# Rework of the end of the stream: the last block handles its tail fields first, runs the top layers by quarters, and finishes through a hand-placed closing schedule, with smaller pools and index loads per block

A Trainium2 kernel in Tile, reviewed for correctness before it was run.

## The reference

~~~python
import numpy as np
import jax
import jax.numpy as jnp
def _softmax(x, axis=-1):
    return jax.nn.softmax(x, axis=axis)
def _gelu(x):
    return jax.nn.gelu(x, approximate=True)
def _silu(x):
    return jax.nn.silu(x)
def _sigmoid(x):
    return jax.nn.sigmoid(x)
def _layernorm(x, axis=-1, eps=1e-5):
    m = jnp.mean(x, axis=axis, keepdims=True)
    v = jnp.var(x, axis=axis, keepdims=True)
    return (x - m) / jnp.sqrt(v + eps)
def _scatter_add(tgt, idx, src, axis=0):
    return tgt.at[idx].add(src)
def _segment_sum(src, seg, n):
    return jax.ops.segment_sum(src, seg, n)
kernel_name = 'mk_rec_standalone_d1_rec_7086f9'
def setup_inputs(seed: int = 0):
    np.random.seed(seed)
    _w = jnp.asarray
    def _rec_inputs():
        import jax
        import jax.numpy as jnp
        _rk = jax.random.key(seed)
        r_batch_user = jnp.stack([jax.random.randint(jax.random.fold_in(jax.random.fold_in(_rk, 1), 0), (16384,), 18, 99999, jnp.int32), jax.random.randint(jax.random.fold_in(jax.random.fold_in(_rk, 1), 1), (16384,), 0, 99995, jnp.int32), jax.random.randint(jax.random.fold_in(jax.random.fold_in(_rk, 1), 2), (16384,), 0, 99985, jnp.int32), jax.random.randint(jax.random.fold_in(jax.random.fold_in(_rk, 1), 3), (16384,), 4, 99995, jnp.int32), jax.random.randint(jax.random.fold_in(jax.random.fold_in(_rk, 1), 4), (16384,), 6, 99990, jnp.int32), jax.random.randint(jax.random.fold_in(jax.random.fold_in(_rk, 1), 5), (16384,), 6, 100000, jnp.int32), jax.random.randint(jax.random.fold_in(jax.random.fold_in(_rk, 1), 6), (16384,), 12, 99990, jnp.int32), jax.random.randint(jax.random.fold_in(jax.random.fold_in(_rk, 1), 7), (16384,), 2, 99999, jnp.int32), jax.random.randint(jax.random.fold_in(jax.random.fold_in(_rk, 1), 8), (16384,), 1, 99986, jnp.int32), jax.random.randint(jax.random.fold_in(jax.random.fold_in(_rk, 1), 9), (16384,), 14, 99993, jnp.int32), jax.random.randint(jax.random.fold_in(jax.random.fold_in(_rk, 1), 10), (16384,), 13, 99999, jnp.int32), jax.random.randint(jax.random.fold_in(jax.random.fold_in(_rk, 1), 11), (16384,), 5, 99957, jnp.int32), jax.random.randint(jax.random.fold_in(jax.random.fold_in(_rk, 1), 12), (16384,), 1, 100001, jnp.int32), jax.random.randint(jax.random.fold_in(jax.random.fold_in(_rk, 1), 13), (16384,), 12, 99995, jnp.int32), jax.random.randint(jax.random.fold_in(jax.random.fold_in(_rk, 1), 14), (16384,), 13, 100001, jnp.int32), jax.random.randint(jax.random.fold_in(jax.random.fold_in(_rk, 1), 15), (16384,), 30, 99998, jnp.int32), jax.random.randint(jax.random.fold_in(jax.random.fold_in(_rk, 1), 16), (16384,), 18, 100001, jnp.int32), jax.random.randint(jax.random.fold_in(jax.random.fold_in(_rk, 1), 17), (16384,), 12, 100000, jnp.int32), jax.random.randint(jax.random.fold_in(jax.random.fold_in(_rk, 1), 18), (16384,), 1, 99997, jnp.int32), jax.random.randint(jax.random.fold_in(jax.random.fold_in(_rk, 1), 19), (16384,), 8, 100001, jnp.int32), jax.random.randint(jax.random.fold_in(jax.random.fold_in(_rk, 1), 20), (16384,), 12, 100000, jnp.int32), jax.random.randint(jax.random.fold_in(jax.random.fold_in(_rk, 1), 21), (16384,), 37, 99995, jnp.int32), jax.random.randint(jax.random.fold_in(jax.random.fold_in(_rk, 1), 22), (16384,), 7, 99989, jnp.int32), jax.random.randint(jax.random.fold_in(jax.random.fold_in(_rk, 1), 23), (16384,), 0, 100000, jnp.int32), jax.random.randint(jax.random.fold_in(jax.random.fold_in(_rk, 1), 24), (16384,), 9, 99998, jnp.int32), jax.random.randint(jax.random.fold_in(jax.random.fold_in(_rk, 1), 25), (16384,), 6, 99989, jnp.int32), jax.random.randint(jax.random.fold_in(jax.random.fold_in(_rk, 1), 26), (16384,), 5, 99998, jnp.int32), jax.random.randint(jax.random.fold_in(jax.random.fold_in(_rk, 1), 27), (16384,), 5, 99996, jnp.int32), jax.random.randint(jax.random.fold_in(jax.random.fold_in(_rk, 1), 28), (16384,), 6, 99984, jnp.int32), jax.random.randint(jax.random.fold_in(jax.random.fold_in(_rk, 1), 29), (16384,), 19, 99963, jnp.int32), jax.random.randint(jax.random.fold_in(jax.random.fold_in(_rk, 1), 30), (16384,), 3, 99967, jnp.int32), jax.random.randint(jax.random.fold_in(jax.random.fold_in(_rk, 1), 31), (16384,), 44, 99980, jnp.int32), jax.random.randint(jax.random.fold_in(jax.random.fold_in(_rk, 1), 32), (16384,), 6, 99998, jnp.int32), jax.random.randint(jax.random.fold_in(jax.random.fold_in(_rk, 1), 33), (16384,), 29, 99988, jnp.int32), jax.random.randint(jax.random.fold_in(jax.random.fold_in(_rk, 1), 34), (16384,), 52, 99996, jnp.int32), jax.random.randint(jax.random.fold_in(jax.random.fold_in(_rk, 1), 35), (16384,), 27, 100001, jnp.int32), jax.random.randint(jax.random.fold_in(jax.random.fold_in(_rk, 1), 36), (16384,), 0, 99997, jnp.int32), jax.random.randint(jax.random.fold_in(jax.random.fold_in(_rk, 1), 37), (16384,), 7, 99980, jnp.int32), jax.random.randint(jax.random.fold_in(jax.random.fold_in(_rk, 1), 38), (16384,), 9, 99998, jnp.int32), jax.random.randint(jax.random.fold_in(jax.random.fold_in(_rk, 1), 39), (16384,), 21, 99998, jnp.int32), jax.random.randint(jax.random.fold_in(jax.random.fold_in(_rk, 1), 40), (16384,), 0, 99994, jnp.int32), jax.random.randint(jax.random.fold_in(jax.random.fold_in(_rk, 1), 41), (16384,), 3, 99997, jnp.int32), jax.random.randint(jax.random.fold_in(jax.random.fold_in(_rk, 1), 42), (16384,), 8, 99991, jnp.int32), jax.random.randint(jax.random.fold_in(jax.random.fold_in(_rk, 1), 43), (16384,), 19, 99987, jnp.int32), jax.random.randint(jax.random.fold_in(jax.random.fold_in(_rk, 1), 44), (16384,), 20, 99994, jnp.int32), jax.random.randint(jax.random.fold_in(jax.random.fold_in(_rk, 1), 45), (16384,), 22, 99981, jnp.int32), jax.random.randint(jax.random.fold_in(jax.random.fold_in(_rk, 1), 46), (16384,), 12, 99991, jnp.int32), jax.random.randint(jax.random.fold_in(jax.random.fold_in(_rk, 1), 47), (16384,), 4, 99984, jnp.int32), jax.random.randint(jax.random.fold_in(jax.random.fold_in(_rk, 1), 48), (16384,), 20, 99995, jnp.int32), jax.random.randint(jax.random.fold_in(jax.random.fold_in(_rk, 1), 49), (16384,), 22, 100001, jnp.int32), jax.random.randint(jax.random.fold_in(jax.random.fold_in(_rk, 1), 50), (16384,), 2, 99996, jnp.int32), jax.random.randint(jax.random.fold_in(jax.random.fold_in(_rk, 1), 51), (16384,), 14, 99985, jnp.int32), jax.random.randint(jax.random.fold_in(jax.random.fold_in(_rk, 1), 52), (16384,), 4, 99996, jnp.int32), jax.random.randint(jax.random.fold_in(jax.random.fold_in(_rk, 1), 53), (16384,), 9, 99978, jnp.int32), jax.random.randint(jax.random.fold_in(jax.random.fold_in(_rk, 1), 54), (16384,), 7, 99994, jnp.int32), jax.random.randint(jax.random.fold_in(jax.random.fold_in(_rk, 1), 55), (16384,), 20, 99984, jnp.int32), jax.random.randint(jax.random.fold_in(jax.random.fold_in(_rk, 1), 56), (16384,), 23, 99994, jnp.int32), jax.random.randint(jax.random.fold_in(jax.random.fold_in(_rk, 1), 57), (16384,), 6, 99993, jnp.int32), jax.random.randint(jax.random.fold_in(jax.random.fold_in(_rk, 1), 58), (16384,), 22, 99991, jnp.int32), jax.random.randint(jax.random.fold_in(jax.random.fold_in(_rk, 1), 59), (16384,), 3, 99995, jnp.int32), jax.random.randint(jax.random.fold_in(jax.random.fold_in(_rk, 1), 60), (16384,), 9, 99988, jnp.int32), jax.random.randint(jax.random.fold_in(jax.random.fold_in(_rk, 1), 61), (16384,), 4, 99991, jnp.int32), jax.random.randint(jax.random.fold_in(jax.random.fold_in(_rk, 1), 62), (16384,), 13, 99992, jnp.int32), jax.random.randint(jax.random.fold_in(jax.random.fold_in(_rk, 1), 63), (16384,), 17, 99981, jnp.int32), jax.random.randint(jax.random.fold_in(jax.random.fold_in(_rk, 1), 64), (16384,), 5, 99997, jnp.int32), jax.random.randint(jax.random.fold_in(jax.random.fold_in(_rk, 1), 65), (16384,), 12, 99990, jnp.int32), jax.random.randint(jax.random.fold_in(jax.random.fold_in(_rk, 1), 66), (16384,), 46, 99984, jnp.int32), jax.random.randint(jax.random.fold_in(jax.random.fold_in(_rk, 1), 67), (16384,), 9, 99960, jnp.int32), jax.random.randint(jax.random.fold_in(jax.random.fold_in(_rk, 1), 68), (16384,), 26, 99988, jnp.int32)], axis=1)
        r_batch_label = jax.random.randint(jax.random.fold_in(_rk, 2), (16384, 1), 1, 99989, jnp.int32)
        return r_batch_user, r_batch_label
    r_batch_user, r_batch_label = _rec_inputs()
    def _L0_rec_setup():
        import jax, jax.numpy as jnp
        import numpy as np
        ITEM_NUM = 100000
        E = 96
        FG = [20, 20, 10, 10, 2, 2, 2, 1, 1, 1]
        F = sum(FG)
        G = len(FG)
        B = 8192
        EPS_DICE = 1e-09
        EPS_BN = 1e-05
        def _bn_eval(x, eps):
            return x * (1.0 / np.sqrt(1.0 + eps))
        def _dice(x, alpha, eps):
            p = jax.nn.sigmoid(_bn_eval(x, eps))
            return (alpha * (1.0 - p) + p) * x
        def _forward(batch_user, batch_label, emb, W1, b1, a1, W2, b2, W3, b3, Wf1, bf1, af1, Wf2, bf2, af2, Wf3, bf3, window):
            u = emb[batch_user]
            ql = emb[batch_label[:, 0]]
            q = jnp.broadcast_to(ql[:, None, :], u.shape)
            z = jnp.concatenate([q, u, q - u, q * u], axis=-1)
            h = _dice(z @ W1 + b1, a1, EPS_DICE)
            h = h @ W2 + b2
            att = h @ W3 + b3
            eff = (batch_user < ITEM_NUM)[..., None]
            pre = jnp.where(eff, u * att, 0.0)
            pooled = jnp.einsum('gf,bfe->bge', window, pre).reshape(u.shape[0], G * E)
            x = jnp.concatenate([pooled, ql], axis=-1)
            h = _dice(_bn_eval(x @ Wf1 + bf1, EPS_BN), af1, EPS_DICE)
            h = _dice(_bn_eval(h @ Wf2 + bf2, EPS_BN), af2, EPS_DICE)
            return h @ Wf3 + bf3
        key = jax.random.key(seed)
        k = jax.random.split(key, 16)
        def xav(kk, shape):
            return jax.random.normal(kk, shape, jnp.float32) * np.sqrt(2.0 / (shape[0] + shape[1]))
        emb = jax.random.normal(k[0], (ITEM_NUM + 1, E), jnp.float32) * 0.0001
        W1 = xav(k[1], (4 * E, 64))
        b1 = jnp.zeros((64,), jnp.float32)
        a1 = jax.random.uniform(k[2], (64,), jnp.float32)
        W2 = xav(k[3], (64, 16))
        b2 = jnp.zeros((16,), jnp.float32)
        W3 = xav(k[4], (16, 1))
        b3 = jnp.zeros((1,), jnp.float32)
        Wf1 = xav(k[5], ((G + 1) * E, 200))
        bf1 = jnp.zeros((200,), jnp.float32)
        af1 = jax.random.uniform(k[6], (200,), jnp.float32)
        Wf2 = xav(k[7], (200, 80))
        bf2 = jnp.zeros((80,), jnp.float32)
        af2 = jax.random.uniform(k[8], (80,), jnp.float32)
        Wf3 = xav(k[9], (80, 1))
        bf3 = jnp.zeros((1,), jnp.float32)
        wm = np.zeros((G, F), np.float32)
        s = 0
        for i, f in enumerate(FG):
            wm[i, s:s + f] = 1.0
            s += f
        window = jnp.asarray(wm)
        batch_user = jax.random.randint(k[10], (B, F), 0, ITEM_NUM + 1)
        batch_label = jax.random.randint(k[11], (B, 1), 0, ITEM_NUM)
        return dict(batch_user=batch_user, batch_label=batch_label, emb=emb, W1=W1, b1=b1, a1=a1, W2=W2, b2=b2, W3=W3, b3=b3, Wf1=Wf1, bf1=bf1, af1=af1, Wf2=Wf2, bf2=bf2, af2=af2, Wf3=Wf3, bf3=bf3, window=window)
    _L0_rec_all = _L0_rec_setup()
    _L0_rec_in = {k: v for k, v in _L0_rec_all.items() if k in ('emb', 'W1', 'b1', 'a1', 'W2', 'b2', 'W3', 'b3', 'Wf1', 'bf1', 'af1', 'Wf2', 'bf2', 'af2', 'Wf3', 'bf3', 'window', )}
    del _L0_rec_all
    return {
        "r_batch_user": r_batch_user,
        "r_batch_label": r_batch_label,
        "L0_rec_emb": _L0_rec_in["emb"],
        "L0_rec_W1": _L0_rec_in["W1"],
        "L0_rec_b1": _L0_rec_in["b1"],
        "L0_rec_a1": _L0_rec_in["a1"],
        "L0_rec_W2": _L0_rec_in["W2"],
        "L0_rec_b2": _L0_rec_in["b2"],
        "L0_rec_W3": _L0_rec_in["W3"],
        "L0_rec_b3": _L0_rec_in["b3"],
        "L0_rec_Wf1": _L0_rec_in["Wf1"],
        "L0_rec_bf1": _L0_rec_in["bf1"],
        "L0_rec_af1": _L0_rec_in["af1"],
        "L0_rec_Wf2": _L0_rec_in["Wf2"],
        "L0_rec_bf2": _L0_rec_in["bf2"],
        "L0_rec_af2": _L0_rec_in["af2"],
        "L0_rec_Wf3": _L0_rec_in["Wf3"],
        "L0_rec_bf3": _L0_rec_in["bf3"],
        "L0_rec_window": _L0_rec_in["window"],
    }
def reference(r_batch_user, r_batch_label, L0_rec_emb, L0_rec_W1, L0_rec_b1, L0_rec_a1, L0_rec_W2, L0_rec_b2, L0_rec_W3, L0_rec_b3, L0_rec_Wf1, L0_rec_bf1, L0_rec_af1, L0_rec_Wf2, L0_rec_bf2, L0_rec_af2, L0_rec_Wf3, L0_rec_bf3, L0_rec_window):
    import jax
    import jax.numpy as jnp
    def _L0_rec_ref(batch_user, batch_label, emb, W1, b1, a1, W2, b2, W3, b3, Wf1, bf1, af1, Wf2, bf2, af2, Wf3, bf3, window):
        import jax, jax.numpy as jnp
        import numpy as np
        ITEM_NUM = 100000
        E = 96
        FG = [20, 20, 10, 10, 2, 2, 2, 1, 1, 1]
        F = sum(FG)
        G = len(FG)
        B = 8192
        EPS_DICE = 1e-09
        EPS_BN = 1e-05
        def _bn_eval(x, eps):
            return x * (1.0 / np.sqrt(1.0 + eps))
        def _dice(x, alpha, eps):
            p = jax.nn.sigmoid(_bn_eval(x, eps))
            return (alpha * (1.0 - p) + p) * x
        def _forward(batch_user, batch_label, emb, W1, b1, a1, W2, b2, W3, b3, Wf1, bf1, af1, Wf2, bf2, af2, Wf3, bf3, window):
            u = emb[batch_user]
            ql = emb[batch_label[:, 0]]
            q = jnp.broadcast_to(ql[:, None, :], u.shape)
            z = jnp.concatenate([q, u, q - u, q * u], axis=-1)
            h = _dice(z @ W1 + b1, a1, EPS_DICE)
            h = h @ W2 + b2
            att = h @ W3 + b3
            eff = (batch_user < ITEM_NUM)[..., None]
            pre = jnp.where(eff, u * att, 0.0)
            pooled = jnp.einsum('gf,bfe->bge', window, pre).reshape(u.shape[0], G * E)
            x = jnp.concatenate([pooled, ql], axis=-1)
            h = _dice(_bn_eval(x @ Wf1 + bf1, EPS_BN), af1, EPS_DICE)
            h = _dice(_bn_eval(h @ Wf2 + bf2, EPS_BN), af2, EPS_DICE)
            return h @ Wf3 + bf3
        return _forward(batch_user, batch_label, emb, W1, b1, a1, W2, b2, W3, b3, Wf1, bf1, af1, Wf2, bf2, af2, Wf3, bf3, window)
    y = _L0_rec_ref(r_batch_user, r_batch_label, L0_rec_emb, L0_rec_W1, L0_rec_b1, L0_rec_a1, L0_rec_W2, L0_rec_b2, L0_rec_W3, L0_rec_b3, L0_rec_Wf1, L0_rec_bf1, L0_rec_af1, L0_rec_Wf2, L0_rec_bf2, L0_rec_af2, L0_rec_Wf3, L0_rec_bf3, L0_rec_window)
    return y
~~~

## The kernel before

This version passed the check below.

~~~python
from contextlib import ExitStack
import numpy as np
import concourse.bass as bass
import concourse.tile as tile
from concourse import mybir
from concourse._compat import with_exitstack
from concourse.masks import make_identity
F32 = mybir.dt.float32
I32 = mybir.dt.int32
AF = mybir.ActivationFunctionType
ALU = mybir.AluOpType
PSUM = bass.MemoryType.PSUM
P = 128
B, F, E, G = 16384, 69, 96, 10
ITEM_NUM = 100000
H1, H2 = 64, 16
D1, D2 = 200, 80
DH = D1 // 2
BLK = 512
NBLK = B // BLK
FM = 64
NTAIL = F - FM
NS = BLK // FM
NMAIN = BLK // NS
NCH = NMAIN + NTAIL
NQ = BLK // P
NT = NCH * 4
NCOL = NT + NQ
NPAIR = NBLK * NCH // 2
S_DICE = float(1.0 / np.sqrt(1.0 + 1e-9))
S_BN = float(1.0 / np.sqrt(1.0 + 1e-5))
POOL_LAG = 8
EARLY = 3 * NMAIN // 4
class Pack:
    def __init__(self, **shapes):
        self.places, self.width = {}, 0
        for name, (row, n, m) in shapes.items():
            self.places[name] = slice(row, row + n), slice(self.width, self.width + m)
            self.width += m
    def of(self, tile, name):
        p, c = self.places[name]
        return tile[p, c]
    def fill(self, **values):
        t = np.zeros((P, self.width), np.float32)
        for name, v in values.items():
            p, c = self.places[name]
            t[p, c] = v
        return t
NEAR = Pack(
    W1=(0, E, 4 * H1),
    b1=(E, 1, H1),
    a1=(0, P, 1),
    W2T=(0, H2, 2 * H1),
    W3=(0, H2, 1),
    b2=(0, H2, 1),
    b3=(0, P, 1),
    wtile=(0, P, 2 * G),
)
FAR = Pack(
    wrow=(0, E, NTAIL * G),
    Wf1=(0, E, (G + 1) * D1),
    Wf2=(0, DH, 2 * D2),
    Wf3=(0, D2, 1),
    bf1=(0, DH, 2),
    af1=(0, DH, 2),
    bf2=(0, D2, 1),
    af2=(0, D2, 1),
    bf3=(0, P, 1),
)
@with_exitstack
def rec_kernel(
    ctx: ExitStack,
    tc: tile.TileContext,
    idx: bass.AP,
    emb: bass.AP,
    rows: bass.AP,
    near: bass.AP,
    far: bass.AP,
    out: bass.AP,
):
    nc = tc.nc
    const = ctx.enter_context(tc.tile_pool(name="const", bufs=1))
    ipool = ctx.enter_context(tc.tile_pool(name="ipool", bufs=2))
    upool = ctx.enter_context(tc.tile_pool(name="upool", bufs=14))
    tpool = ctx.enter_context(tc.tile_pool(name="tpool", bufs=5))
    hpool = ctx.enter_context(tc.tile_pool(name="hpool", bufs=3))
    ypool = ctx.enter_context(tc.tile_pool(name="ypool", bufs=8))
    rpool = ctx.enter_context(tc.tile_pool(name="rpool", bufs=2))
    bpool = ctx.enter_context(tc.tile_pool(name="bpool", bufs=2))
    xpool = ctx.enter_context(tc.tile_pool(name="xpool", bufs=1))
    def by_field(ap):
        return ap.rearrange("e (s o) -> e s o", o=1).to_broadcast([ap.shape[0], NS, FM])
    def load_ids(n):
        t = ipool.tile([P, 2, NCOL], I32, tag="ids", name=f"ids{n}")
        nc.sync.dma_start(out=t.rearrange("p b n -> p (b n)"), in_=idx[n // 2])
        return {n: t[:, 0, :], n + 1: t[:, 1, :]}
    ids = load_ids(0)
    wn = const.tile([P, NEAR.width], F32, name="wn")
    nc.sync.dma_start(out=wn, in_=near)
    wf = const.tile([P, FAR.width], F32, name="wf")
    nc.scalar.dma_start(out=wf, in_=far)
    ident = const.tile([P, P], F32, name="ident")
    make_identity(nc, ident)
    w1 = NEAR.of(wn, "W1").rearrange("e (k h) -> e k h", h=H1)
    Cq = const.tile([E + 1, H1], F32, name="Cq")
    nc.vector.tensor_add(Cq[0:E, :], w1[:, 0, :], w1[:, 2, :])
    nc.vector.tensor_copy(Cq[E : E + 1], NEAR.of(wn, "b1"))
    Wp = w1[:, 3, :]
    As = [const.tile([P, NMAIN // 4, H1], F32, name=f"A{i}") for i in range(2)]
    nc.vector.tensor_sub(As[0][0:E, 0, :], w1[:, 1, :], w1[:, 2, :])
    nc.vector.tensor_copy(As[0][0:E, 1:, :], As[0][0:E, 0:1, :].to_broadcast([E, NMAIN // 4 - 1, H1]))
    nc.vector.tensor_copy(As[1][0:E], As[0][0:E])
    A = As[0][0:E, 0, :]
    uTs = [[const.tile([P, 512], F32, name=f"uT{v}_{i}") for i in range(3)] for v in range(4)]
    def ones():
        for i in range(3):
            for v in range(4):
                nc.vector.tensor_copy(
                    uTs[v][i][E:P, :].rearrange("e (s f) -> e s f", f=FM),
                    by_field(ident[E:P, E + v * NS : E + (v + 1) * NS]),
                )
    qTs = []
    for i in range(2):
        t = const.tile([E + 1, BLK], F32, name=f"qT{i}")
        nc.vector.memset(t[E : E + 1, :], 1.0)
        qTs.append(t)
    a1c = NEAR.of(wn, "a1")
    na1c = const.tile([P, 1], F32, name="na1c")
    nc.vector.tensor_scalar(na1c, a1c, -1.0, 1.0, ALU.mult, ALU.add)
    w3 = NEAR.of(wn, "W3")
    w3b = const.tile([H2, E], F32, name="w3b")
    nc.vector.tensor_copy(w3b, w3.to_broadcast([H2, E]))
    b2m = const.tile([H2, P], F32, name="b2m")
    nc.vector.tensor_copy(b2m, NEAR.of(wn, "b2").to_broadcast([H2, P]))
    v2 = const.tile([P, 32], F32, name="v2")
    nc.vector.memset(v2, 0.0)
    vrep = const.tile([P, E], F32, name="vrep")
    bb = const.tile([P, 1], F32, name="bb")
    R = NEAR.of(wn, "wtile")
    wr = FAR.of(wf, "wrow").rearrange("e (f g) -> e f g", g=G)
    wf1 = FAR.of(wf, "Wf1").rearrange("e (k n) -> e k n", n=D1)
    wf2 = FAR.of(wf, "Wf2").rearrange("e (k n) -> e k n", n=D2)
    wf3 = FAR.of(wf, "Wf3")
    bf1c = [FAR.of(wf, "bf1")[:, i : i + 1] for i in range(2)]
    af1c = [FAR.of(wf, "af1")[:, i : i + 1] for i in range(2)]
    bf2c = FAR.of(wf, "bf2")
    af2c = FAR.of(wf, "af2")
    bf3c = FAR.of(wf, "bf3")
    res = const.tile([P, NBLK * NQ], F32, name="res")
    def dice_weights(b, a, name):
        sb, sa, sna = (const.tile(list(b.shape), F32, name=f"{name}_{k}") for k in range(3))
        nc.vector.tensor_scalar_mul(sb, b, S_BN * S_DICE)
        nc.vector.tensor_scalar_mul(sa, a, S_BN)
        nc.vector.tensor_scalar(sna, a, -S_BN, S_BN, ALU.mult, ALU.add)
        return sb, sa, sna
    dice1 = [dice_weights(b, a, f"dice1_{i}") for i, (b, a) in enumerate(zip(bf1c, af1c))]
    dice2 = dice_weights(bf2c, af2c, "dice2")
    with tc.tile_pool(name="prep_ps", bufs=1, space=PSUM) as pps:
        pv = pps.tile([P, E], F32, name="pv")
        nc.tensor.matmul(pv, NEAR.of(wn, "W2T"), w3b, start=True, stop=True)
        nc.vector.tensor_copy(vrep, pv)
        for i in range(2):
            nc.vector.tensor_copy(v2[i * H1 : (i + 1) * H1, i : i + 1], pv[i * H1 : (i + 1) * H1, 0:1])
        pb = pps.tile([P, 1], F32, name="pb")
        nc.tensor.matmul(pb, b2m, w3, start=True, stop=True)
        nc.vector.tensor_add(bb, pb, NEAR.of(wn, "b3"))
    ps_tr = ctx.enter_context(tc.tile_pool(name="ps_tr", bufs=2, space=PSUM))
    ps_h = ctx.enter_context(tc.tile_pool(name="ps_h", bufs=2, space=PSUM))
    ps_x = ctx.enter_context(tc.tile_pool(name="ps_x", bufs=2, space=PSUM))
    ps_acc = ctx.enter_context(tc.tile_pool(name="ps_acc", bufs=1, space=PSUM))
    ps_m = ctx.enter_context(tc.tile_pool(name="ps_m", bufs=1, space=PSUM))
    V = const.tile([E, NTAIL, D1], F32, name="V")
    def tail_weights(f):
        nc.vector.tensor_scalar_mul(V[:, f, :], wf1[:, 0, :], wr[:, f, 0:1])
        for g in range(1, G):
            nc.vector.scalar_tensor_tensor(
                V[:, f, :], wf1[:, g, :], wr[:, f, g : g + 1], V[:, f, :], ALU.mult, ALU.add
            )
    def gather(table, dst, index):
        nc.gpsimd.indirect_dma_start(
            out=dst,
            out_offset=None,
            in_=table,
            in_offset=bass.IndirectOffsetOnAxis(ap=index, axis=0),
        )
    def chunk(c):
        n, k = divmod(c, NCH)
        if n == NBLK - 1 and k >= EARLY:
            k = NMAIN + k - EARLY if k < EARLY + NTAIL else k - NTAIL
        return n, k
    def head_gather(n):
        q = bpool.tile([P, NQ, E], F32, tag="q", name=f"q{n}")
        for k in range(NQ):
            gather(emb, q[:, k, :], ids[n][:, NT + k : NT + k + 1])
        return q
    def head_turn(n, q):
        pq = ps_x.tile([E, BLK], F32, tag="x", name=f"pq{n}")
        for k in range(NQ):
            nc.tensor.transpose(pq[:, k * P : (k + 1) * P], q[:, k, :], ident)
        nc.vector.tensor_copy(qTs[n % 2][0:E, 0:BLK], pq)
    def head_rows(n):
        for h in range(2):
            pc = ps_x.tile([P, NMAIN // 8, H1], F32, tag="x", name=f"pc{n}_{h}")
            for k in range(NMAIN // 8):
                x = (h * NMAIN // 8 + k) * 4 * NS
                nc.tensor.matmul(pc[E:P, k, :], qTs[n % 2][:, x : x + 4 * NS], Cq, start=True, stop=True)
            nc.scalar.copy(As[n % 2][E:P, h * NMAIN // 8 : (h + 1) * NMAIN // 8, :], pc[E:P])
    turns = [0] * 4
    def room(k):
        v = k % 4 if k < NMAIN else turns.index(min(turns))
        turns[v] += 1
        return uTs[v][turns[v] % len(uTs[v])]
    def fetch(i):
        u = upool.tile([P, 8, E], F32, tag="u", name=f"u{i}")
        uT = []
        quT = tpool.tile([E, 2, 512], F32, tag="quT", name=f"quT{i}")
        for j in range(2):
            n, k = chunk(2 * i + j)
            ptr = ps_tr.tile([E, 512], F32, tag="tr", name=f"ptr{i}_{j}")
            for t in range(4):
                gather(rows, u[:, 4 * j + t, :], ids[n][:, 4 * k + t : 4 * k + t + 1])
                nc.tensor.transpose(ptr[:, t * P : (t + 1) * P], u[:, 4 * j + t, :], ident)
            q = qTs[n % 2][0:E]
            if k < NMAIN:
                nc.vector.tensor_tensor(
                    quT[:, j, :].rearrange("e (s f) -> e s f", f=FM),
                    ptr.rearrange("e (s f) -> e s f", f=FM),
                    by_field(q[:, k * NS : (k + 1) * NS]),
                    ALU.mult,
                )
            else:
                nc.vector.tensor_tensor(quT[:, j, :], ptr, q[:, 0:BLK], ALU.mult)
            uT.append(room(k))
            nc.scalar.copy(uT[j][0:E], ptr)
        return u, uT, quT
    def hidden(i, uT, quT):
        ph = ps_h.tile([P, 512], F32, tag="h", name=f"ph{i}")
        places = [chunk(2 * i + j) for j in range(2)]
        sums = [ph[j * H1 : (j + 1) * H1, :] for j in range(2)]
        for (n, k), p in zip(places, sums):
            if k >= NMAIN:
                nc.tensor.matmul(p, Cq, qTs[n % 2], start=True, stop=False)
        for j, ((n, k), p) in enumerate(zip(places, sums)):
            if k < NMAIN:
                nc.tensor.matmul(p, As[n % 2][:, k // 4, :], uT[j], start=True, stop=False)
            else:
                nc.tensor.matmul(p, A, uT[j][0:E], start=False, stop=False)
        for j, p in enumerate(sums):
            nc.tensor.matmul(p, Wp, quT[:, j, :], start=False, stop=True)
        y = ypool.tile([P, 512], F32, tag="y", name=f"y{i}")
        nc.scalar.activation(y, ph, AF.Sigmoid, scale=S_DICE)
        nc.scalar.activation(y, y, AF.Identity, bias=a1c, scale=na1c)
        nc.vector.tensor_mul(y, ph, y)
        return y
    def attend_rows(b, ys):
        pr = ps_x.tile([P, 512], F32, tag="x", name=f"prow{b}")
        for k, y in enumerate(ys):
            nc.tensor.matmul(pr[32 * k : 32 * (k + 1), :], v2, y, start=True, stop=True)
        row = rpool.tile([P, 512], F32, tag="row", name=f"row{b}")
        nc.scalar.copy(row, pr)
        return row
    def attend_tail(i, j, y, uT):
        n, k = chunk(2 * i + j)
        pa = ps_x.tile([E, 512], F32, tag="x", name=f"pa{i}_{j}")
        nc.tensor.matmul(pa, vrep[j * H1 : (j + 1) * H1, :], y[j * H1 : (j + 1) * H1, :], start=True, stop=True)
        nc.vector.scalar_tensor_tensor(pres[n][:, k - NMAIN, :], pa, bb[0:E], uT[j][0:E], ALU.add, ALU.mult)
    def spread(b, row):
        pt = ps_x.tile([P, 4, 4, 32], F32, tag="x", name=f"patt{b}")
        for t in range(4):
            nc.tensor.transpose(pt[:, t].rearrange("p k j -> p (k j)"), row[:, t * P : (t + 1) * P], ident)
        rw = rpool.tile([P, 16, 2, 2 * G], F32, tag="rw", name=f"rw{b}")
        for j in range(2):
            nc.vector.scalar_tensor_tensor(
                rw[:, :, j, :],
                pt.rearrange("p t k j -> p (t k) j")[:, :, j : j + 1].to_broadcast([P, 16, 2 * G]),
                bb,
                R.rearrange("p (o g) -> p o g", o=1).to_broadcast([P, 16, 2 * G]),
                ALU.add,
                ALU.mult,
            )
        return rw
    def pool(i, u, rw):
        todo = [(j, *chunk(2 * i + j)) for j in range(2)]
        todo = [(j, n, k) for j, n, k in todo if k < NMAIN]
        if not todo:
            return
        pa = ps_acc.tile([E, 2, NS, G], F32, tag="acc", name=f"acc{i}")
        for j, n, k in todo:
            for t in range(4):
                nc.tensor.matmul(
                    pa[:, j, 2 * t : 2 * t + 2, :].rearrange("e n g -> e (n g)"),
                    u[:, 4 * j + t, :],
                    rw[:, 4 * t + i % 4, j, :],
                    start=True,
                    stop=True,
                )
        if len(todo) == 2:
            _, n, k = todo[0]
            nc.vector.tensor_copy(
                pooled[n][:, :, k * NS : (k + 2) * NS].rearrange("e g s -> e s g"),
                pa.rearrange("e j s g -> e (j s) g"),
            )
        else:
            j, n, k = todo[0]
            nc.vector.tensor_copy(
                pooled[n][:, :, k * NS : (k + 1) * NS].rearrange("e g s -> e s g"), pa[:, j]
            )
    def dice(x, g, p, b, weights):
        sb, sa, sna = weights
        nc.scalar.activation(g, p, AF.Sigmoid, bias=sb, scale=S_BN * S_DICE)
        nc.scalar.activation(g, g, AF.Identity, bias=sa, scale=sna)
        nc.vector.scalar_tensor_tensor(x, p, b, g, ALU.add, ALU.mult)
    KTOP = G + 1 + NTAIL
    def top1(n, cols, h, part, p1):
        if part == 0:
            p1 = ps_m.tile([DH, BLK], F32, tag="m", name=f"p1_{n}_{h}_{cols.start}")[:, cols]
        for k in range(part * KTOP // 4, (part + 1) * KTOP // 4):
            if k <= G:
                w, x = wf1[:, k], pooled[n][:, k, cols] if k < G else qTs[n % 2][0:E, cols]
            else:
                w, x = V[:, k - G - 1], pres[n][:, k - G - 1, cols]
            nc.tensor.matmul(p1, w[:, h * DH : (h + 1) * DH], x, start=(k == 0), stop=(k == KTOP - 1))
        if part < 3:
            return p1
        g1 = xpool.tile([DH, BLK], F32, tag="g1", name=f"g1_{n}_{h}_{cols.start}")[:, cols]
        dice(x1s[n][:, h, cols], g1, p1, bf1c[h], dice1[h])
    def top2(n, cols):
        x2 = xpool.tile([D2, BLK], F32, tag="x2", name=f"x2_{n}_{cols.start}")[:, cols]
        g2 = xpool.tile([DH, BLK], F32, tag="g1", name=f"g2_{n}_{cols.start}")[0:D2, cols]
        p2 = ps_m.tile([D2, BLK], F32, tag="m", name=f"p2_{n}_{cols.start}")[:, cols]
        for i in range(2):
            nc.tensor.matmul(p2, wf2[:, i, :], x1s[n][:, i, cols], start=(i == 0), stop=(i == 1))
        dice(x2, g2, p2, bf2c, dice2)
        return x2
    def top3(n, cols, x2):
        k0, k1 = cols.start // P, cols.stop // P
        p3 = ps_m.tile([P, k1 - k0], F32, tag="m", name=f"p3_{n}_{cols.start}")
        for k in range(k1 - k0):
            nc.tensor.matmul(p3[:, k : k + 1], x2[:, k * P : (k + 1) * P], wf3, start=True, stop=True)
        nc.vector.tensor_scalar(res[:, n * NQ + k0 : n * NQ + k1], p3, bf3c, None, ALU.add)
    def store():
        p4 = ps_m.tile([NBLK * NQ, P], F32, tag="m", name="p4")
        nc.tensor.transpose(p4, res, ident)
        r = xpool.tile([NBLK * NQ, P], F32, tag="g1", name="r")
        nc.vector.tensor_copy(r, p4)
        nc.sync.dma_start(out=out.rearrange("(m p) o -> m (p o)", p=P), in_=r)
    pooled, pres, x1s, x2s, qs, us, hs, ys, bands, rws, p1s = ({} for _ in range(11))
    def top_steps(n, cols):
        def half(h, part):
            if n not in x1s:
                x1s[n] = xpool.tile([DH, 2, BLK], F32, tag="x1", name=f"x1_{n}")
            p1s[n] = top1(n, cols, h, part, p1s.get(n))
        steps = [lambda h=h, part=part: half(h, part) for h in range(2) for part in range(4)]
        steps.append(lambda: x2s.__setitem__(n, top2(n, cols)))
        steps.append(lambda: top3(n, cols, x2s.pop(n)))
        return steps
    plan = {}
    def at(step, work):
        plan.setdefault(step, []).append(work)
    for n in range(NBLK):
        first, end = n * NCH // 2, ((n + 1) * NCH - 1) // 2
        if n > 0:
            if n % 2 == 0:
                at(first - 24, lambda n=n: ids.update(load_ids(n)))
            at(first - 14, lambda n=n: qs.__setitem__(n, head_gather(n)))
            at(first - 11, lambda n=n: head_turn(n, qs.pop(n)))
            at(first - 9, lambda n=n: head_rows(n))
        if n < NBLK - 1:
            for s, work in enumerate(top_steps(n, slice(0, BLK))):
                at(end + POOL_LAG + 4 + s, work)
        else:
            for s, work in enumerate(top_steps(n, slice(0, BLK // 2))):
                at(NPAIR - 7 + s, work)
            for s, work in enumerate(top_steps(n, slice(BLK // 2, BLK))):
                at(end + POOL_LAG + 1 + s, work)
    for f in range(NTAIL):
        at(2 + 2 * f, lambda f=f: tail_weights(f))
    with tc.manual_schedule():
        qs[0] = head_gather(0)
        head_turn(0, qs.pop(0))
        head_rows(0)
        ones()
        for i in range(NPAIR + POOL_LAG + 16):
            if 0 <= i - POOL_LAG < NPAIR and i - POOL_LAG in us:
                k = i - POOL_LAG
                pool(k, us.pop(k), rws[k // 4])
            if 0 <= i - 3 < NPAIR and (i - 3) % 4 == 3:
                b = (i - 3) // 4
                bands[b] = attend_rows(b, [ys[4 * b + k] for k in range(4)])
            if 0 <= i - 3 < NPAIR:
                k = i - 3
                uT = hs.pop(k)[0]
                for j in range(2):
                    if chunk(2 * k + j)[1] >= NMAIN:
                        attend_tail(k, j, ys[k], uT)
            if 0 <= i - 4 < NPAIR and (i - 4) % 4 == 3:
                b = (i - 4) // 4
                rws[b] = spread(b, bands.pop(b))
                for k in range(4):
                    ys.pop(4 * b + k)
            if 0 <= i - 2 < NPAIR:
                ys[i - 2] = hidden(i - 2, *hs[i - 2])
            if i == NPAIR - 1:
                for k in range(i - 7, i - 3):
                    pool(k, us.pop(k), rws[k // 4])
            if i < NPAIR:
                for j in range(2):
                    n, k = chunk(2 * i + j)
                    if n not in pooled:
                        pooled[n] = bpool.tile([E, G, BLK], F32, tag="pooled", name=f"pooled{n}")
                        pres[n] = xpool.tile([E, NTAIL, BLK], F32, tag="pre", name=f"pre{n}")
                u, uT, quT = fetch(i)
                us[i], hs[i] = u, (uT, quT)
            for work in plan.pop(i, []):
                work()
        store()
    assert not plan
def kernel(**inputs):
    import concourse.bacc as bacc
    from concourse.bass_utils import run_bass_kernel_spmd
    x = {k.removeprefix("L0_rec_").removeprefix("r_"): np.asarray(v) for k, v in inputs.items()}
    user = x["batch_user"].reshape(NBLK, BLK, F)
    main = user[:, :, :FM].reshape(NBLK, NMAIN * 4, P).transpose(0, 2, 1)
    tail = user[:, :, FM:].reshape(NBLK, NQ, P, NTAIL).transpose(0, 2, 3, 1).reshape(NBLK, P, NTAIL * NQ)
    labels = x["batch_label"].reshape(NBLK, NQ, P).transpose(0, 2, 1)
    window = x["window"]
    wtile = np.zeros((2, FM, 2, G), np.float32)
    for n in range(2):
        wtile[n, :, n, :] = window[:, :FM].T
    ids = np.concatenate([main, tail, labels], axis=2)
    def side_by_side(a, n):
        return a.reshape(n, -1, a.shape[1]).transpose(1, 0, 2).reshape(-1, n * a.shape[1])
    arrays = {
        "idx": ids.reshape(NBLK // 2, 2, P, NCOL).transpose(0, 2, 1, 3).reshape(NBLK // 2, P, 2 * NCOL),
        "emb": x["emb"],
        "rows": np.concatenate([x["emb"][:ITEM_NUM], np.zeros((1, E), np.float32)], axis=0),
        "near": NEAR.fill(
            W1=side_by_side(x["W1"], 4),
            b1=x["b1"],
            a1=np.tile(x["a1"], 2)[:, None],
            W2T=np.tile(x["W2"].T, 2),
            W3=x["W3"],
            b2=x["b2"][:, None],
            b3=x["b3"],
            wtile=wtile.reshape(P, 2 * G),
        ),
        "far": FAR.fill(
            wrow=window[:, FM:].T.reshape(-1),
            Wf1=side_by_side(x["Wf1"], G + 1),
            Wf2=side_by_side(x["Wf2"], 2),
            Wf3=x["Wf3"],
            bf1=x["bf1"].reshape(2, DH).T,
            af1=x["af1"].reshape(2, DH).T,
            bf2=x["bf2"][:, None],
            af2=x["af2"][:, None],
            bf3=x["bf3"],
        ),
    }
    arrays = {f"in_{k}": np.ascontiguousarray(v) for k, v in arrays.items()}
    nc = bacc.Bacc("TRN2", target_bir_lowering=False, num_devices=1)
    args = [
        nc.dram_tensor(k, v.shape, mybir.dt.from_np(v.dtype), kind="ExternalInput").ap() for k, v in arrays.items()
    ]
    out = nc.dram_tensor("out_0", (B, 1), F32, kind="ExternalOutput").ap()
    with tile.TileContext(nc) as tc:
        rec_kernel(tc, *args, out)
    r = run_bass_kernel_spmd(nc, [arrays], core_ids=[0])
    return r.results[0]["out_0"]
~~~

## The change

The change aims to shorten the drain after the last gather. The last block takes its five tail fields before its main chunks, so its top network can run in four quarters of 128 samples as soon as each quarter is pooled. The last eight pairs get an explicit schedule with tighter lags, and the last four of them get attention groups of two pairs. The final 128 outputs leave through their own row matmul and DMA, while the other 127 columns are transposed and stored earlier. Index loads become one per block, and two pools shrink, to pay for a second tail buffer.

~~~diff
--- before.py
+++ after.py
@@ -29,9 +29,9 @@
 NPAIR = NBLK * NCH // 2
 S_DICE = float(1.0 / np.sqrt(1.0 + 1e-9))
 S_BN = float(1.0 / np.sqrt(1.0 + 1e-5))
 POOL_LAG = 8
-EARLY = 3 * NMAIN // 4
+CLOSE = 8
 class Pack:
     def __init__(self, **shapes):
         self.places, self.width = {}, 0
         for name, (row, n, m) in shapes.items():
@@ -81,21 +81,21 @@
     nc = tc.nc
     const = ctx.enter_context(tc.tile_pool(name="const", bufs=1))
     ipool = ctx.enter_context(tc.tile_pool(name="ipool", bufs=2))
     upool = ctx.enter_context(tc.tile_pool(name="upool", bufs=14))
-    tpool = ctx.enter_context(tc.tile_pool(name="tpool", bufs=5))
+    tpool = ctx.enter_context(tc.tile_pool(name="tpool", bufs=4))
     hpool = ctx.enter_context(tc.tile_pool(name="hpool", bufs=3))
-    ypool = ctx.enter_context(tc.tile_pool(name="ypool", bufs=8))
+    ypool = ctx.enter_context(tc.tile_pool(name="ypool", bufs=6))
     rpool = ctx.enter_context(tc.tile_pool(name="rpool", bufs=2))
     bpool = ctx.enter_context(tc.tile_pool(name="bpool", bufs=2))
     xpool = ctx.enter_context(tc.tile_pool(name="xpool", bufs=1))
     def by_field(ap):
         return ap.rearrange("e (s o) -> e s o", o=1).to_broadcast([ap.shape[0], NS, FM])
     def load_ids(n):
-        t = ipool.tile([P, 2, NCOL], I32, tag="ids", name=f"ids{n}")
-        nc.sync.dma_start(out=t.rearrange("p b n -> p (b n)"), in_=idx[n // 2])
-        return {n: t[:, 0, :], n + 1: t[:, 1, :]}
-    ids = load_ids(0)
+        t = ipool.tile([P, NCOL], I32, tag="ids", name=f"ids{n}")
+        nc.sync.dma_start(out=t, in_=idx[n])
+        return t
+    ids = {0: load_ids(0)}
     wn = const.tile([P, NEAR.width], F32, name="wn")
     nc.sync.dma_start(out=wn, in_=near)
     wf = const.tile([P, FAR.width], F32, name="wf")
     nc.scalar.dma_start(out=wf, in_=far)
@@ -184,10 +184,10 @@
             in_offset=bass.IndirectOffsetOnAxis(ap=index, axis=0),
         )
     def chunk(c):
         n, k = divmod(c, NCH)
-        if n == NBLK - 1 and k >= EARLY:
-            k = NMAIN + k - EARLY if k < EARLY + NTAIL else k - NTAIL
+        if n == NBLK - 1:
+            k = (k - NTAIL) % NCH
         return n, k
     def head_gather(n):
         q = bpool.tile([P, NQ, E], F32, tag="q", name=f"q{n}")
         for k in range(NQ):
@@ -209,13 +209,15 @@
     def room(k):
         v = k % 4 if k < NMAIN else turns.index(min(turns))
         turns[v] += 1
         return uTs[v][turns[v] % len(uTs[v])]
-    def fetch(i):
+    def fetch(i, between=None):
         u = upool.tile([P, 8, E], F32, tag="u", name=f"u{i}")
         uT = []
         quT = tpool.tile([E, 2, 512], F32, tag="quT", name=f"quT{i}")
         for j in range(2):
+            if j == 1 and between:
+                between()
             n, k = chunk(2 * i + j)
             ptr = ps_tr.tile([E, 512], F32, tag="tr", name=f"ptr{i}_{j}")
             for t in range(4):
                 gather(rows, u[:, 4 * j + t, :], ids[n][:, 4 * k + t : 4 * k + t + 1])
@@ -251,36 +253,42 @@
         nc.scalar.activation(y, ph, AF.Sigmoid, scale=S_DICE)
         nc.scalar.activation(y, y, AF.Identity, bias=a1c, scale=na1c)
         nc.vector.tensor_mul(y, ph, y)
         return y
-    def attend_rows(b, ys):
-        pr = ps_x.tile([P, 512], F32, tag="x", name=f"prow{b}")
-        for k, y in enumerate(ys):
-            nc.tensor.matmul(pr[32 * k : 32 * (k + 1), :], v2, y, start=True, stop=True)
-        row = rpool.tile([P, 512], F32, tag="row", name=f"row{b}")
+    def attend_rows(b, n):
+        pr = ps_x.tile([P, 512], F32, tag="x", name=f"prow{b}")[0 : 32 * n]
+        for k in range(n):
+            nc.tensor.matmul(pr[32 * k : 32 * (k + 1), :], v2, ys[b + k], start=True, stop=True)
+        row = rpool.tile([P, 512], F32, tag="row", name=f"row{b}")[0 : 32 * n]
         nc.scalar.copy(row, pr)
-        return row
+        bands[b] = row
     def attend_tail(i, j, y, uT):
         n, k = chunk(2 * i + j)
         pa = ps_x.tile([E, 512], F32, tag="x", name=f"pa{i}_{j}")
         nc.tensor.matmul(pa, vrep[j * H1 : (j + 1) * H1, :], y[j * H1 : (j + 1) * H1, :], start=True, stop=True)
         nc.vector.scalar_tensor_tensor(pres[n][:, k - NMAIN, :], pa, bb[0:E], uT[j][0:E], ALU.add, ALU.mult)
-    def spread(b, row):
-        pt = ps_x.tile([P, 4, 4, 32], F32, tag="x", name=f"patt{b}")
+    def spread(b, n):
+        row = bands.pop(b)
+        pt = ps_x.tile([P, 4, n, 32], F32, tag="x", name=f"patt{b}")
         for t in range(4):
-            nc.tensor.transpose(pt[:, t].rearrange("p k j -> p (k j)"), row[:, t * P : (t + 1) * P], ident)
-        rw = rpool.tile([P, 16, 2, 2 * G], F32, tag="rw", name=f"rw{b}")
+            nc.tensor.transpose(
+                pt[:, t].rearrange("p k j -> p (k j)"), row[:, t * P : (t + 1) * P], ident[0 : 32 * n, 0 : 32 * n]
+            )
+        rw = rpool.tile([P, 16, 2, 2 * G], F32, tag="rw", name=f"rw{b}")[:, 0 : 4 * n]
         for j in range(2):
             nc.vector.scalar_tensor_tensor(
                 rw[:, :, j, :],
-                pt.rearrange("p t k j -> p (t k) j")[:, :, j : j + 1].to_broadcast([P, 16, 2 * G]),
+                pt.rearrange("p t k j -> p (t k) j")[:, :, j : j + 1].to_broadcast([P, 4 * n, 2 * G]),
                 bb,
-                R.rearrange("p (o g) -> p o g", o=1).to_broadcast([P, 16, 2 * G]),
+                R.rearrange("p (o g) -> p o g", o=1).to_broadcast([P, 4 * n, 2 * G]),
                 ALU.add,
                 ALU.mult,
             )
-        return rw
-    def pool(i, u, rw):
+        for k in range(n):
+            rws[b + k] = rw[:, k::n]
+            ys.pop(b + k)
+    def pool(i):
+        u, rw = us.pop(i), rws.pop(i)
         todo = [(j, *chunk(2 * i + j)) for j in range(2)]
         todo = [(j, n, k) for j, n, k in todo if k < NMAIN]
         if not todo:
             return
@@ -289,9 +297,9 @@
             for t in range(4):
                 nc.tensor.matmul(
                     pa[:, j, 2 * t : 2 * t + 2, :].rearrange("e n g -> e (n g)"),
                     u[:, 4 * j + t, :],
-                    rw[:, 4 * t + i % 4, j, :],
+                    rw[:, t, j, :],
                     start=True,
                     stop=True,
                 )
         if len(todo) == 2:
@@ -314,12 +322,14 @@
     def top1(n, cols, h, part, p1):
         if part == 0:
             p1 = ps_m.tile([DH, BLK], F32, tag="m", name=f"p1_{n}_{h}_{cols.start}")[:, cols]
         for k in range(part * KTOP // 4, (part + 1) * KTOP // 4):
-            if k <= G:
-                w, x = wf1[:, k], pooled[n][:, k, cols] if k < G else qTs[n % 2][0:E, cols]
+            if k < NTAIL:
+                w, x = V[:, k], pres[n][:, k, cols]
+            elif k == NTAIL:
+                w, x = wf1[:, G], qTs[n % 2][0:E, cols]
             else:
-                w, x = V[:, k - G - 1], pres[n][:, k - G - 1, cols]
+                w, x = wf1[:, k - NTAIL - 1], pooled[n][:, k - NTAIL - 1, cols]
             nc.tensor.matmul(p1, w[:, h * DH : (h + 1) * DH], x, start=(k == 0), stop=(k == KTOP - 1))
         if part < 3:
             return p1
         g1 = xpool.tile([DH, BLK], F32, tag="g1", name=f"g1_{n}_{h}_{cols.start}")[:, cols]
@@ -337,84 +347,111 @@
         p3 = ps_m.tile([P, k1 - k0], F32, tag="m", name=f"p3_{n}_{cols.start}")
         for k in range(k1 - k0):
             nc.tensor.matmul(p3[:, k : k + 1], x2[:, k * P : (k + 1) * P], wf3, start=True, stop=True)
         nc.vector.tensor_scalar(res[:, n * NQ + k0 : n * NQ + k1], p3, bf3c, None, ALU.add)
-    def store():
-        p4 = ps_m.tile([NBLK * NQ, P], F32, tag="m", name="p4")
-        nc.tensor.transpose(p4, res, ident)
-        r = xpool.tile([NBLK * NQ, P], F32, tag="g1", name="r")
+    def store(n):
+        p4 = ps_x.tile([n, P], F32, tag="x", name="p4")
+        nc.tensor.transpose(p4, res[:, 0:n], ident)
+        r = xpool.tile([n, P], F32, tag="r", name="r")
         nc.vector.tensor_copy(r, p4)
-        nc.sync.dma_start(out=out.rearrange("(m p) o -> m (p o)", p=P), in_=r)
+        nc.sync.dma_start(out=out[0 : n * P].rearrange("(m p) o -> m (p o)", p=P), in_=r)
+    def top3_last(x2):
+        p3 = ps_m.tile([1, P], F32, tag="m", name="p3_last")
+        nc.tensor.matmul(p3, wf3, x2, start=True, stop=True)
+        r = xpool.tile([1, P], F32, tag="r1", name="r1")
+        nc.vector.tensor_scalar(r, p3, bf3c[0:1], None, ALU.add)
+        nc.sync.dma_start(out=out[B - P :].rearrange("p o -> o p"), in_=r)
     pooled, pres, x1s, x2s, qs, us, hs, ys, bands, rws, p1s = ({} for _ in range(11))
     def top_steps(n, cols):
         def half(h, part):
             if n not in x1s:
                 x1s[n] = xpool.tile([DH, 2, BLK], F32, tag="x1", name=f"x1_{n}")
             p1s[n] = top1(n, cols, h, part, p1s.get(n))
         steps = [lambda h=h, part=part: half(h, part) for h in range(2) for part in range(4)]
         steps.append(lambda: x2s.__setitem__(n, top2(n, cols)))
-        steps.append(lambda: top3(n, cols, x2s.pop(n)))
+        if n * BLK + cols.stop < B:
+            steps.append(lambda: top3(n, cols, x2s.pop(n)))
+        else:
+            steps.append(lambda: top3_last(x2s.pop(n)))
         return steps
+    def rows_of(b, n):
+        return lambda: attend_rows(b, n)
+    def spread_of(b, n):
+        return lambda: spread(b, n)
+    def pool_of(k):
+        return lambda: pool(k)
+    def hidden_of(k):
+        return lambda: ys.__setitem__(k, hidden(k, *hs[k]))
+    def tails_of(k):
+        def work():
+            uT = hs.pop(k)[0]
+            for j in range(2):
+                if chunk(2 * k + j)[1] >= NMAIN:
+                    attend_tail(k, j, ys[k], uT)
+        return work
+    def fetch_of(k, between=()):
+        def work():
+            for j in range(2):
+                n = chunk(2 * k + j)[0]
+                if n not in pooled:
+                    pooled[n] = bpool.tile([E, G, BLK], F32, tag="pooled", name=f"pooled{n}")
+                    pres[n] = xpool.tile([E, NTAIL, BLK], F32, tag=f"pre{n == NBLK - 1}", name=f"pre{n}")
+            u, uT, quT = fetch(k, lambda: [w() for w in between])
+            us[k], hs[k] = u, (uT, quT)
+        return work
     plan = {}
-    def at(step, work):
-        plan.setdefault(step, []).append(work)
+    def at(step, *work):
+        plan.setdefault(step, []).extend(work)
+    close = NPAIR - CLOSE
+    for i in range(close):
+        if i >= POOL_LAG:
+            at(i, pool_of(i - POOL_LAG))
+        if i >= 3 and (i - 3) % 4 == 3:
+            at(i, rows_of(i - 6, 4))
+        if i >= 3:
+            at(i, tails_of(i - 3))
+        if i >= 4 and (i - 4) % 4 == 3:
+            at(i, spread_of(i - 7, 4))
+        if i >= 2:
+            at(i, hidden_of(i - 2))
+        at(i, fetch_of(i))
+    c = close
+    at(c, pool_of(c - 8), pool_of(c - 7), tails_of(c - 3), hidden_of(c - 2), fetch_of(c))
+    at(c + 1, pool_of(c - 6), pool_of(c - 5), tails_of(c - 2), hidden_of(c - 1), fetch_of(c + 1))
+    at(c + 2, rows_of(c - 4, 4), tails_of(c - 1), hidden_of(c), spread_of(c - 4, 4), pool_of(c - 4), fetch_of(c + 2))
+    at(c + 3, pool_of(c - 3), pool_of(c - 2), hidden_of(c + 1), fetch_of(c + 3, [hidden_of(c + 2)]))
+    at(c + 4, pool_of(c - 1), fetch_of(c + 4, [hidden_of(c + 3)]))
+    at(c + 5, rows_of(c, 4), spread_of(c, 4), pool_of(c), fetch_of(c + 5, [hidden_of(c + 4)]))
+    at(c + 6, pool_of(c + 1), pool_of(c + 2), fetch_of(c + 6, [hidden_of(c + 5)]))
+    at(c + 7, pool_of(c + 3), rows_of(c + 4, 2), fetch_of(c + 7, [spread_of(c + 4, 2), hidden_of(c + 6)]))
     for n in range(NBLK):
         first, end = n * NCH // 2, ((n + 1) * NCH - 1) // 2
         if n > 0:
-            if n % 2 == 0:
-                at(first - 24, lambda n=n: ids.update(load_ids(n)))
+            at(first - 20, lambda n=n: ids.__setitem__(n, load_ids(n)))
             at(first - 14, lambda n=n: qs.__setitem__(n, head_gather(n)))
             at(first - 11, lambda n=n: head_turn(n, qs.pop(n)))
             at(first - 9, lambda n=n: head_rows(n))
         if n < NBLK - 1:
             for s, work in enumerate(top_steps(n, slice(0, BLK))):
                 at(end + POOL_LAG + 4 + s, work)
-        else:
-            for s, work in enumerate(top_steps(n, slice(0, BLK // 2))):
-                at(NPAIR - 7 + s, work)
-            for s, work in enumerate(top_steps(n, slice(BLK // 2, BLK))):
-                at(end + POOL_LAG + 1 + s, work)
     for f in range(NTAIL):
         at(2 + 2 * f, lambda f=f: tail_weights(f))
+    quarter = [top_steps(NBLK - 1, slice(r * P, (r + 1) * P)) for r in range(NQ)]
+    for s in range(10):
+        at(c - 4 + s // 3, quarter[0][s])
+        at(c + s // 3, quarter[1][s])
+    d = NPAIR
+    at(d, pool_of(c + 4), hidden_of(c + 7), pool_of(c + 5), *quarter[2][0:4], rows_of(c + 6, 2), *quarter[2][4:8])
+    at(d, quarter[2][8], spread_of(c + 6, 2), quarter[2][9], quarter[3][0])
+    at(d, pool_of(c + 6), pool_of(c + 7), lambda: store(B // P - 1), *quarter[3][1:])
     with tc.manual_schedule():
         qs[0] = head_gather(0)
         head_turn(0, qs.pop(0))
         head_rows(0)
         ones()
-        for i in range(NPAIR + POOL_LAG + 16):
-            if 0 <= i - POOL_LAG < NPAIR and i - POOL_LAG in us:
-                k = i - POOL_LAG
-                pool(k, us.pop(k), rws[k // 4])
-            if 0 <= i - 3 < NPAIR and (i - 3) % 4 == 3:
-                b = (i - 3) // 4
-                bands[b] = attend_rows(b, [ys[4 * b + k] for k in range(4)])
-            if 0 <= i - 3 < NPAIR:
-                k = i - 3
-                uT = hs.pop(k)[0]
-                for j in range(2):
-                    if chunk(2 * k + j)[1] >= NMAIN:
-                        attend_tail(k, j, ys[k], uT)
-            if 0 <= i - 4 < NPAIR and (i - 4) % 4 == 3:
-                b = (i - 4) // 4
-                rws[b] = spread(b, bands.pop(b))
-                for k in range(4):
-                    ys.pop(4 * b + k)
-            if 0 <= i - 2 < NPAIR:
-                ys[i - 2] = hidden(i - 2, *hs[i - 2])
-            if i == NPAIR - 1:
-                for k in range(i - 7, i - 3):
-                    pool(k, us.pop(k), rws[k // 4])
-            if i < NPAIR:
-                for j in range(2):
-                    n, k = chunk(2 * i + j)
-                    if n not in pooled:
-                        pooled[n] = bpool.tile([E, G, BLK], F32, tag="pooled", name=f"pooled{n}")
-                        pres[n] = xpool.tile([E, NTAIL, BLK], F32, tag="pre", name=f"pre{n}")
-                u, uT, quT = fetch(i)
-                us[i], hs[i] = u, (uT, quT)
+        for i in range(NPAIR + 1):
             for work in plan.pop(i, []):
                 work()
-        store()
     assert not plan
 def kernel(**inputs):
     import concourse.bacc as bacc
     from concourse.bass_utils import run_bass_kernel_spmd
@@ -430,9 +467,9 @@
     ids = np.concatenate([main, tail, labels], axis=2)
     def side_by_side(a, n):
         return a.reshape(n, -1, a.shape[1]).transpose(1, 0, 2).reshape(-1, n * a.shape[1])
     arrays = {
-        "idx": ids.reshape(NBLK // 2, 2, P, NCOL).transpose(0, 2, 1, 3).reshape(NBLK // 2, P, 2 * NCOL),
+        "idx": ids,
         "emb": x["emb"],
         "rows": np.concatenate([x["emb"][:ITEM_NUM], np.zeros((1, E), np.float32)], axis=0),
         "near": NEAR.fill(
             W1=side_by_side(x["W1"], 4),
~~~

## The check

The check is the build for the chip, then a run in the instruction-level simulator with its race detector on. The run must end, and the outputs must be finite and agree with the reference within bounds. The ways it can end:

A. it passes
B. a data race: two accesses to the same memory (SBUF, PSUM or DRAM) that nothing orders, a PSUM bank conflict among them
C. a semaphore race: a wait that different increments can meet, or an increment or clear that is not ordered with a wait and can change what the wait sees
D. deadlock or hang: instructions wait on each other for ever, whether the build finds the cycle, the simulator stops, or the run times out
E. NaN or inf turns up in an output or on the way
F. wrong values: finite, but they differ from the reference by more than the check allows
G. a read of memory that was never written or still holds another tile's data, or an access out of bounds
H. the build refuses the kernel: no space, an operand or instruction that the hardware rules do not allow, or a check of the builder such as low-precision accumulation
I. the chip stops the program with an error

## The review, before the run

**SBUF space.** This is the tightest budget. Additions per partition:
- a second `pre` tag, 10240 B;
- `r` and `r1`, 512 B each.

Savings:
- `tpool` 5→4, 4096 B;
- `ypool` 8→6, 4096 B;
- `ids`, 2240 B.

The net is +832 B. Summing every pool with small tiles rounded to 32 B:
- const about 55488, ids 2240, u 43008, quT 16384;
- y 12288, rpool 9216, bpool 44032, xpool 29696.

The total is about 212352 B. The Trainium skill's SBUF page gives 224 KiB less 16 KiB of descriptor scratch, which is 212992 B. It fits with roughly 640 B spare.

**PSUM.** The pools still take 2+2+2+1+1 = 8 banks. `ps_m` has one slot:
- block 30's top steps end at step 1090;
- quarter 0 runs at 1092–1095 and quarter 1 at 1096–1099;
- quarters 2 and 3 run at 1104.

`quarter[3][0]` opens a `p1` only after `quarter[2][9]` has consumed its `p3`. `store` sits inside that open group but takes its bank from `ps_x`, so it cannot block.

**Closing order (c = 1096, a multiple of 4).**
- Every hidden, rows, spread and pool for c-8..c+7 appears exactly once.
- `rows_of(c, 4)` at c+5 follows `hidden_of(c + 3)` at c+4.
- `rows_of(c + 4, 2)` at c+7 follows `hidden_of(c + 5)`.
- `spread_of(c + 4, 2)` precedes `pool_of(c + 4)`.
- `rows_of(c + 6, 2)` follows `hidden_of(c + 7)`.
- The largest plan key is 1104 and the loop is `range(NPAIR + 1)`, so `assert not plan` holds.

**Slots, live in program order.**
- y peaks at 4 of 6: rows and tails precede the next hidden.
- quT peaks at 3 of 4 or fewer.
- rw is at most 2, since `pool_of(c + 3)` precedes the spread at c+7.
- u is about 8 of 14.
- ids is 2: block n loads at first-20, and block n-2 ended about 35 pairs before first.
- x1 of block 30 is last read at 1089; x1 of block 31 then serves all four quarters in disjoint columns.

**Rotating `uTs`.** These are const tiles, so reuse too early in program order would silently give wrong values. Blocks 30 and 31 now put ten tail chunks in a row through `turns.index(min(turns))`. In all four possible states of `turns`, the same buffer returns no sooner than nine chunks later, at least four pairs. Readers finish within three steps, before that fetch.

**Data ready for the quarters.** `k = (k - NTAIL) % NCH` puts tails at pairs 1069–1071 and main k=0 at pair 1072, j=0, so pooled pairs start at even k.
- Quarter r needs pairs 1072+8r..1079+8r.
- Quarter 1's last is `pool_of(c - 9)` at c-1.
- Quarter 2's last is `pool_of(c - 1)` at c+4.
- `quarter[3][0]` covers k=0..3, which read only `pres`; the rest follows `pool_of(c + 7)`.
- Tails finish at step 1074. `pres[31]` has its own tag, so block 30's, read until about 1089, is untouched.

**Layouts.**
- `rw[:, k::n]` selects t·n+k, matching `(t k)`, with four entries for n=4 and n=2.
- The two-pair transpose takes `[64,128]` with a 64×64 identity, and the copies stay within rows 0:64.
- In `top1`, V/pres, wf1[G]/qT and wf1[g]/pooled keep their pairing across 16 terms.
- `idx[n]` is [128, 280], with main, tail and label columns as before.

**Output.** `store(127)` reads columns 0..126, all written: 124 from blocks 0–30 and three from block 31. `top3_last` yields [1,128] and writes `out[B - P :]`. The two DMAs are disjoint and use separate source tiles. The unwritten column 127 of `res` is never read.

**Numerics.** Only summation order changes.

**Least trust.** The SBUF total, with a few hundred bytes of margin; after it, whether the builder accepts the strided slice `k::n` and the 127-wide transpose.

A 86%, B 1%, C 1%, D 2%, E 1%, F 2%, G 1%, H 5%, I 1%

Forecast: A.

## The result

The version passed the check.

## An earlier try

An earlier version of this change deadlocked:

~~~text
DeadlockException: Deadlock detected!
Tile p3_31_256_72698 (needed by I-72699, InstMatmult from kernel.py::349) is waiting for a slot of tag 'm' of pool 'ps_m' (bufs=1); all of that tag's slots are held by p1_31_0_384_72673.
If the tiles on a line above must be live at the same time, raise bufs= for their tag or give some of them another tag.
  line 504, in kernel: with tile.TileContext(nc) as tc:
~~~

From that version to this one:

~~~diff
--- before.py
+++ after.py
@@ -349,9 +349,9 @@
             nc.tensor.matmul(p3[:, k : k + 1], x2[:, k * P : (k + 1) * P], wf3, start=True, stop=True)
         nc.vector.tensor_scalar(res[:, n * NQ + k0 : n * NQ + k1], p3, bf3c, None, ALU.add)
     def store(n):
-        p4 = ps_m.tile([n, P], F32, tag="m", name="p4")
+        p4 = ps_x.tile([n, P], F32, tag="x", name="p4")
         nc.tensor.transpose(p4, res[:, 0:n], ident)
-        r = xpool.tile([n, P], F32, tag="g1", name="r")
+        r = xpool.tile([n, P], F32, tag="r", name="r")
         nc.vector.tensor_copy(r, p4)
         nc.sync.dma_start(out=out[0 : n * P].rearrange("(m p) o -> m (p o)", p=P), in_=r)
     def top3_last(x2):
@@ -441,10 +441,8 @@
         at(c + s // 3, quarter[1][s])
     d = NPAIR
     at(d, pool_of(c + 4), hidden_of(c + 7), pool_of(c + 5), *quarter[2][0:4], rows_of(c + 6, 2), *quarter[2][4:8])
-    at(d, spread_of(c + 6, 2), quarter[2][8], *quarter[3][0:1])
-    at(d, pool_of(c + 6), pool_of(c + 7))
-    at(d, quarter[2][9], lambda: store(B // P - 1))
-    at(d, *quarter[3][1:])
+    at(d, quarter[2][8], spread_of(c + 6, 2), quarter[2][9], quarter[3][0])
+    at(d, pool_of(c + 6), pool_of(c + 7), lambda: store(B // P - 1), *quarter[3][1:])
     with tc.manual_schedule():
         qs[0] = head_gather(0)
         head_turn(0, qs.pop(0))
~~~

## Why

The resource the earlier try ran short of is `ps_m`, one slot of tag "m" shared by `p1`, `p2` and `p3`, and by `p4` in the earlier try. A `p1` stays open over four parts: part 0 takes the slot, and only part 3 reads it in `dice`.

The earlier try decides this place. Its order at step d was `quarter[2][8]`, `quarter[3][0]`, two pools, `quarter[2][9]`, `store`, `quarter[3][1:]`. The names in the message follow `p1_{n}_{h}_{cols.start}` and `p3_{n}_{cols.start}`. So the holder, `p1_31_0_384`, is the first half of quarter 3, opened by `quarter[3][0]`. The waiter, `p3_31_256`, belongs to quarter 2 and comes from `quarter[2][9]`. The holder comes first in code. The waiter follows, and the holder's remaining matmuls and its `dice` come after the waiter. The waiting matmul therefore blocks the TensorE work that would close the group and free the slot.

The passing version orders `quarter[2][8], spread_of(c + 6, 2), quarter[2][9], quarter[3][0]`. The `p3` is now read by its `tensor_scalar` before the next `p1` opens. `store` still stands inside the open `p1`, but `p4 = ps_x.tile(...)` takes another pool. By the code, moving `quarter[2][9]` alone would have left `p4` waiting for the same `p1`; that variant was not run. Giving `r` its own tag lets quarter 3's `g1` avoid waiting for the store's DMA. By the code, the old tag would have cost time without closing a cycle (not run).

The other quarters do not meet in `ps_m`. Block 30's top steps run at 1081 to 1090, quarter 0 at 1092 to 1095, quarter 1 at 1096 to 1099, and quarters 2 and 3 at 1104.

The second `pre` tag is just as necessary by the code. Chunk 2139, the first of block 31, is j=1 of pair 1069, so `tails_of(1069)` first writes `pres[31]` at step 1072. The last read of `pres[30]` is k=4 in `half(1, 1)`, at step 1086. With one tag, the VectorE write would wait for matmuls 14 steps later, while TensorE needs VectorE for the fetches in between (not run).

Data arrive before the quarters read them. The five tails end at chunk 2143, so main k=0 opens pair 1072 and each quarter is exactly eight pairs. Quarter 1 needs pairs up to c-9, pooled at c-1. Quarter 2 needs pairs up to c-1, pooled at c+4. `top1` now starts with the tail terms, so `quarter[3][0]` reads only `pres`; the `pooled` terms follow `pool_of(c + 7)`. In the former term order its first terms would have read `pooled` columns not yet written.

The smaller pools hold. At most four `y` tiles are live in code order against six slots, since each `rows_of` and `tails_of` stands before the next `hidden_of`. A `quT` is read by `hidden` two steps after its fetch, and one step after it from pair c+2 on, against four slots.

The two-pair groups keep their layout: `rw[:, k::n]` picks t·n+k, which is how `(t k)` is laid out, and `pool` reads `rw[:, t, j, :]`.

The output is covered once. `store(B // P - 1)` writes rows 0 to 16255 from 127 columns, and `top3_last` writes the last 128 from its own tile.

The evidence does not settle how much SBUF is left or whether the new close is faster, and no run shows either `ps_m` edit alone. No timing is shown.

## On a chip

The pass does not show the time saved, nor how the gathers behave beside VectorE. The Trainium skill's "SBUF — State Buffer" page says descriptors for DMAs from the GpSimd queue can starve while VectorE runs in a two-port mode, which would change the timing of this close. No chip run is shown.

## The review in hindsight

The forecast was right. The deciding step was "`quarter[3][0]` opens a `p1` only after `quarter[2][9]` has consumed its `p3`", with the next remark that `store` "takes its bank from `ps_x`, so it cannot block". The earlier try failed at the first of these two points.

Two details were looser than the code. The review has block 30's `pres` "read until about 1089", but `top1` now takes the tail terms first, so the last read is in `half(1, 1)` at 1086. It also explains the `rw` count by `pool_of(c + 3)` preceding the spread at c+7. That spread has a second slot to use in any case, since the last reader of `spread_of(c - 4, 4)`, `pool_of(c - 1)`, stands at c+4; the pools of the two groups before it also stand before `spread_of(c + 6, 2)`. Neither changes the conclusion.

The SBUF total was named as the place of least trust. The build accepted it, but the exact margin remains unconfirmed.

## What to carry to other kernels

When steps of several accumulations are interleaved by hand, list every tile that takes the same single-slot tag and check that none is first written between another's first write and its last read. Under `tc.manual_schedule()`, an accumulation split into parts holds its slot through everything placed between the parts, including small results and the final store. A tile that must be written inside such an open group needs a slot from another pool or tag, or a further slot of the same tag.
